# A change to a kernel

A Trainium2 kernel in raw Bass. Each change is traced through the code before it is run; then its result is given, and at the end why.

## The inputs

From the reference program:

~~~python
kernel_name = 'mk_prb_d1_jaxref_r4_e77f19'
_drawn_inputs = setup_inputs
def setup_inputs(seed: int=0):
    np.random.seed(seed)
    _w = jnp.asarray
    def _L0_attn_setup():
        import jax, jax.numpy as jnp
        import numpy as np
        EMBED_DIM = 256
        NUM_HEADS = 16
        HEAD_DIM = EMBED_DIM // NUM_HEADS
        B, T = (2, 512)
        key = jax.random.key(seed)
        kx, kqkv, kout = jax.random.split(key, 3)
        x = jax.random.normal(kx, (B, T, EMBED_DIM), dtype=jnp.float32)
        bound = 1.0 / np.sqrt(EMBED_DIM)
        w_qkv = jax.random.uniform(kqkv, (EMBED_DIM, 3 * EMBED_DIM), dtype=jnp.float32, minval=-bound, maxval=bound)
        w_out = jax.random.uniform(kout, (EMBED_DIM, EMBED_DIM), dtype=jnp.float32, minval=-bound, maxval=bound)
        return {'x': x, 'w_qkv': w_qkv, 'w_out': w_out}
    _L0_attn_in = _L0_attn_setup()
    def _L0_ffn_setup():
        import jax, jax.numpy as jnp
        import numpy as np
        B, T, D, R, E = (32, 256, 256, 64, 8)
        key = jax.random.key(seed)
        ks = jax.random.split(key, 12)
        inp = {}
        inp['x'] = jax.random.normal(ks[0], (B, T, D), dtype=jnp.float32)
        inp['base_W'] = jax.random.normal(ks[1], (D, D), dtype=jnp.float32) * (1.0 / np.sqrt(D))
        inp['base_b'] = jax.random.normal(ks[2], (D,), dtype=jnp.float32) * 0.01
        inp['disc_mu'] = jax.random.normal(ks[3], (E, D), dtype=jnp.float32) * 0.5
        inp['disc_sigma'] = jax.random.uniform(ks[4], (E, D), dtype=jnp.float32, minval=0.5, maxval=1.5)
        inp['down_W'] = jax.random.normal(ks[5], (E, D, R), dtype=jnp.float32) * (1.0 / np.sqrt(D))
        inp['down_b'] = jax.random.normal(ks[6], (E, R), dtype=jnp.float32) * 0.01
        inp['up_W'] = jax.random.normal(ks[7], (E, R, D), dtype=jnp.float32) * (1.0 / np.sqrt(R))
        inp['up_b'] = jax.random.normal(ks[8], (E, D), dtype=jnp.float32) * 0.01
        inp['conv_W'] = jax.random.normal(ks[9], (E, D, D), dtype=jnp.float32) * 0.02
        inp['conv_b'] = jax.random.normal(ks[10], (E, D), dtype=jnp.float32) * 0.01
        return inp
    _L0_ffn_in = _L0_ffn_setup()
    _d = {'L0_attn_x': _L0_attn_in['x'], 'L0_attn_w_qkv': _L0_attn_in['w_qkv'], 'L0_attn_w_out': _L0_attn_in['w_out'], 'L0_ffn_base_W': _L0_ffn_in['base_W'], 'L0_ffn_base_b': _L0_ffn_in['base_b'], 'L0_ffn_disc_mu': _L0_ffn_in['disc_mu'], 'L0_ffn_disc_sigma': _L0_ffn_in['disc_sigma'], 'L0_ffn_down_W': _L0_ffn_in['down_W'], 'L0_ffn_down_b': _L0_ffn_in['down_b'], 'L0_ffn_up_W': _L0_ffn_in['up_W'], 'L0_ffn_up_b': _L0_ffn_in['up_b'], 'L0_ffn_conv_W': _L0_ffn_in['conv_W'], 'L0_ffn_conv_b': _L0_ffn_in['conv_b']}
    _x0 = _d['L0_attn_x']
    _d['L0_attn_x'] = jax.random.normal(jax.random.fold_in(jax.random.key(seed), 1), (1, 4096, 256), dtype=_x0.dtype)
    del _x0
    return _d
def setup_inputs(seed=0):
    import zlib
    import numpy as np
    out = dict(_drawn_inputs(seed))
    spreads = {}
    factors = {'L0_attn_w_qkv': 4.749,
     'L0_attn_w_out': 4.699,
     'L0_ffn_base_b': 31.832,
     'L0_ffn_down_b': 177.226,
     'L0_ffn_up_b': 64.0,
     'L0_ffn_conv_b': 33.527}
    for name, (base, spread) in spreads.items():
        noise = np.random.default_rng([zlib.crc32(name.encode()), seed]).standard_normal(out[name].shape)
        drawn = base * np.exp(spread * noise) if base else spread * noise
        out[name] = jnp.asarray(drawn.astype(out[name].dtype))
    for name, factor in factors.items():
        out[name] = (out[name] * factor).astype(out[name].dtype)
    return out
~~~

## The kernel

This version passes the check below. Parts that the changes do not touch are left out, as marked.

~~~python
import concourse.bass as bass
from concourse import mybir
from contextlib import ExitStack
F32 = mybir.dt.float32
F16 = mybir.dt.float16
BF16 = mybir.dt.bfloat16
U32 = mybir.dt.uint32
ACT = mybir.ActivationFunctionType
ALU = mybir.AluOpType
AX = mybir.AxisListType
T = 4096
C = 256
HEADS = 16
D = C // HEADS
E = 8
R = 64
P = 128
CH = 512
NCH = T // CH
NT = CH // P
J = 4
NG = HEADS // J
NP = NG // 2
EPS = 1e-5
NEG = -3.0e38
SCALE = 0.25
DMA = 16
Q_PARTS = (0, 0, 1)
K_PARTS = (0, 1, 0)
SK = D * len(Q_PARTS)
SM = SK + 2
HALF = 64
HI = 2.0 ** 14
BOUND = 2.0 ** 9
EXPONENT = 0x7F800000
VW = D + 1
ORDER = [(qc, g) for qc in range(NCH) for g in (0, 1)] + [(qc, g) for qc in range(NCH - 1, -1, -1) for g in (2, 3)]
N_ITEMS = len(ORDER)
N_PAIRS = N_ITEMS // 2
STEPS = [NT * (qc + 1) for qc, _ in ORDER]
START = [sum(STEPS[:n]) for n in range(N_ITEMS + 1)]
N_STEPS = START[-1]
LEAD = 4
Q_SLOTS = 8
Q_LOAD = DMA * 6
Q_USE = Q_LOAD + DMA * 4
def pair_chunk(p):
    return ORDER[2 * p][0]
def plan():
    early = []
    at = [[] for _ in range(N_STEPS + 1)]
    for m, (qc, g) in enumerate(ORDER):
        units = [(m, kc, t, r) for kc in [*range(qc), None] for t in range(NT) for r in range(2)]
        first = START[m - 1] - LEAD if m else -LEAD - STEPS[0]
        steps = (START[m] - LEAD) - first
        for k, u in enumerate(units):
            s = first + k * steps // len(units)
            (early if s < 0 else at[s]).append(u)
    for p in range(N_PAIRS // 2, N_PAIRS):
        n = 2 * p + 3
        for t in range(NT):
            at[START[n] + t if n < N_ITEMS else N_STEPS].append((None, p, t, None))
    return early, at
EARLY, AT = plan()
UNITS = EARLY + [u for units in AT for u in units]
LAST_UNIT = {m: max(k for k, u in enumerate(UNITS) if u[0] == m) for m in range(N_ITEMS)}
OUT_UNIT = {(u[1], u[2]): k for k, u in enumerate(UNITS) if u[0] is None}
def wait(eng, sem, value):
    if value > 0:
        eng.wait_ge(sem, value)
class Kept:
    def __init__(self, nc, ctx):
        def sb(name, shape, dt=F32):
            return ctx.enter_context(nc.sbuf_tensor(name, shape, dt))
        self.k_low = sb("k_low", [P, HEADS // 2, T // 2], F16)
        self.q_st = sb("q_st", [P, Q_SLOTS, 2, CH], F16)
        self.v_sb = sb("v_sb", [P, T // P, HEADS, VW])
        self.w_out = sb("w_out", [P, NP, C])
        self.ident_b = sb("ident_b", [P, P], BF16)
        self.mask = sb("mask", [P, P], BF16)
        self.cexp = sb("cexp", [P, 1])
        self.k_in = [ctx.enter_context(nc.semaphore(f"k_in{c}")) for c in range(NCH)]
        self.q_in = [ctx.enter_context(nc.semaphore(f"q_in{s}")) for s in range(Q_SLOTS)]
        self.sel_in = ctx.enter_context(nc.semaphore("sel_in"))
        self.const_in = ctx.enter_context(nc.semaphore("const_in"))
        self.rest_out = [ctx.enter_context(nc.semaphore(f"rest_out{n}")) for n in range(2)]
def load_k(sp, kept, parts_d, c, into, at):
    for par in range(2):
        for r, part in enumerate(K_PARTS):
            src = parts_d[(2 + part) * C:(3 + part) * C, c * CH:(c + 1) * CH]
            row = par * HALF + r * D
            sp.dma_start(into[row:row + D, :, at:at + CH],
                         src.rearrange("(h two d) t -> two d h t", two=2, d=D)[par]).then_inc(kept.k_in[c], DMA)
def load_selectors(sp, kept, io, into):
    for par in range(2):
        row = par * HALF + SK
        sp.dma_start(into[row:row + 2, :, :].rearrange("p h t -> p (h t)"), io["selectors"])\
          .then_inc(kept.sel_in, DMA)
def load_q(sp, kept, parts_d, n):
    qc, g = ORDER[n]
    slot = n % Q_SLOTS
    for par in range(2):
        for r, part in enumerate(Q_PARTS):
            src = parts_d[part * C + g * J * D:part * C + (g + 1) * J * D, qc * CH:(qc + 1) * CH]
            row = par * HALF + r * D
            sp.dma_start(kept.q_st[row:row + D, slot, :, :],
                         src.rearrange("(h two d) t -> two d h t", two=2, d=D)[par]).then_inc(kept.q_in[slot], DMA)
def layernorm_projections(nc, io, scratch, kept):
    parts_d, rest_d = scratch
    with ExitStack() as ctx:
        def sb(name, shape, dt=F32):
            return ctx.enter_context(nc.sbuf_tensor(name, shape, dt))
        def sem(name):
            return ctx.enter_context(nc.semaphore(name))
        x_sb = sb("x_sb", [P, 3, NT, C])
        xn = sb("xn", [P, 2, NT, C])
        xnT = sb("xnT", [P, 2, T])
        wqkv = sb("wqkv", [P, 2, 3 * C])
        wbase = sb("wbase", [P, 2, C])
        ident = sb("ident", [P, P])
        ones = sb("ones", [P, P])
        ssq = sb("ssq", [P, 2])
        total = sb("total", [P, 2])
        norm = sb("norm", [P, 2])
        inverse = sb("inverse", [P, 2])
        power = sb("power", [P, 2])
        scales = sb("scales", [P, 2])
        both = sb("both", [P, 1])
        unscale = sb("unscale", [P, 1])
# ... lines 130 to 140 left out
        junk = sb("junk", [P, 2, CH], BF16)
        stage = sb("stage", [P, 4, 2, CH], F16)
        muT = sb("muT", [P, 2, E])
        sgT = sb("sgT", [P, 2, E])
# ... lines 145 to 165 left out
        tp = ctx.enter_context(nc.psum_tensor("tp", [P, 2, CH], F32))
        qk_ps = ctx.enter_context(nc.psum_tensor("qk_ps", [P, 2, CH], F32))
        vb_ps = ctx.enter_context(nc.psum_tensor("vb_ps", [P, 4, CH], F32))
# ... lines 169 to 187 left out
        lo_ready = sem("lo_ready")
        parts_out = [sem(f"parts_out{n}") for n in range(4)]
        v_psum = sem("v_psum")
        v_staged = sem("v_staged")
# ... lines 192 to 199 left out
        h_psum = sem("h_psum")
        h_ready = sem("h_ready")
        ffn_ready = sem("ffn_ready")
        ffn_added = sem("ffn_added")
        block = ctx.enter_context(nc.Block())
        def x_rows(c):
            return io["x"][c * CH:(c + 1) * CH, :].rearrange("(t p) n -> p t n", p=P)
        def x_slot(load):
            return load % 3, DMA * (load // 3 + 1)
        @block.sync
        def _(sp):
            def load_x(load):
                slot, done = x_slot(load)
                if load >= 3:
                    earlier = load - 3
                    if earlier < NCH:
                        sp.wait_ge(xn_ready, earlier + 1)
                    else:
                        sp.wait_ge(kept.rest_out[earlier % 2], DMA * ((earlier - NCH) // 2 + 1))
                wait(sp, x_in[slot], done - DMA)
                sp.dma_start(x_sb[:, slot, :, :], x_rows(load % NCH)).then_inc(x_in[slot], DMA)
            def load_expert():
                sp.wait_ge(index_ready, 1)
                expert = sp.value_load(index[0:1, 0:1], min_val=0, max_val=E - 1)
                sp.dma_start(wdown[:, :, :].rearrange("p a b -> p (a b)"),
                             io["down_W"][bass.ds(expert * P, P), :]).then_inc(expert_in, DMA)
                sp.dma_start(bdown[:, :], io["down_b"][bass.ds(expert * R, R), :]).then_inc(expert_in, DMA)
                sp.dma_start(wup[:, :, :].rearrange("p a b -> p (a b)"),
                             io["up_W"][bass.ds(expert * P, P), :]).then_inc(expert_in, DMA)
                sp.dma_start(wconv[:, :, :].rearrange("p a b -> p (a b)"),
                             io["conv_W"][bass.ds(expert * P, P), :]).then_inc(expert_in, DMA)
                sp.dma_start(brow[R:R + 1, :], io["conv_b"][bass.ds(expert, 1), :]).then_inc(expert_in, DMA)
            for c in range(3):
                load_x(c)
            for c in range(NCH):
                if c + 3 < NCH:
                    load_x(c + 3)
                for u in range(4):
                    if c == NCH - 1 and u == 0:
                        load_expert()
                        load_x(NCH)
                        load_x(NCH + 1)
                    sp.wait_ge(lo_ready, c * 4 + u + 1)
                    sp.dma_start(
                        parts_d[(u // 2) * 2 * C:(u // 2 + 1) * 2 * C, c * CH:(c + 1) * CH]
                        .rearrange("(s n) t -> n s t", s=2)[(u % 2) * P:(u % 2 + 1) * P],
                        stage[:, u, :, :]).then_inc(parts_out[u], DMA)
            sp.dma_start(kept.ident_b[:, :], io["identity_b"]).then_inc(kept.const_in, DMA)
            sp.dma_start(kept.mask[:, :], io["mask"]).then_inc(kept.const_in, DMA)
            sp.dma_start(kept.w_out[:, :, :], io["w_out"].rearrange("(g p) n -> p g n", p=P))\
              .then_inc(kept.const_in, DMA)
            load_selectors(sp, kept, io, kept.k_low)
            load_x(NCH + 2)
            for u in range(4):
                sp.wait_ge(parts_out[u], DMA * NCH)
            load_k(sp, kept, parts_d, 0, kept.k_low, 0)
            for n in range(Q_SLOTS):
                load_q(sp, kept, parts_d, n)
            for c in range(NCH):
                sp.wait_ge(ffn_added, c * NT + NT)
                sp.dma_start(rest_d[c * CH:(c + 1) * CH, :].rearrange("(t p) n -> p t n", p=P),
                             x_sb[:, x_slot(NCH + c)[0], :, :]).then_inc(kept.rest_out[c % 2], DMA)
                if c + 3 < NCH:
                    load_x(NCH + c + 3)
                if c in (1, 2, 3):
                    load_k(sp, kept, parts_d, c, kept.k_low, c * CH)
        @block.scalar
        def _(act):
            act.dma_start(wqkv[:, :, :], io["w_qkv"].rearrange("(a p) n -> p a n", p=P)).then_inc(wq_in, DMA)
            act.dma_start(ident[:, :], io["identity"]).then_inc(w_in, DMA)
            act.dma_start(wbase[:, :, :], io["base_W"].rearrange("(a p) n -> p a n", p=P)).then_inc(w_in, DMA)
            act.dma_start(muT[:, :, :], io["disc_mu"].rearrange("(a p) n -> p a n", p=P)).then_inc(w_in, DMA)
            act.dma_start(sgT[:, :, :], io["disc_sigma"].rearrange("(a p) n -> p a n", p=P)).then_inc(w_in, DMA)
            act.wait_ge(set_up, 1)
            act.dma_start(bbase[R:R + 1, :], io["base_b"]).then_inc(w_in, DMA)
            act.wait_ge(wq_in, DMA)
            for n in range(2):
                nc.scalar.activation(junk[:, :, 0:C], wqkv[:, :, n * C:(n + 1) * C], ACT.Square,
                                     accum_out=ssq[:, n:n + 1]).then_inc(ssq_ready, 1)
                act.wait_ge(ssq_ready, n + 1)
            def root(c):
                act.wait_ge(var_ready, c + 1)
                nc.scalar.activation(std[:, :], var[:, :], ACT.Sqrt).then_inc(std_ready, 1)
            def take_transposed(c):
                for h in range(2):
                    act.wait_ge(tp_ready, c * 2 + h + 1)
                    nc.scalar.activation(xnT[:, h, c * CH:(c + 1) * CH], tp[:, h, :], ACT.Copy,
                                         accum_out=sum1[:, h, c:c + 1]).then_inc(tp_copied, 1)
                    wait(act, tp_squared, c * 2 + h - 1)
                    nc.scalar.activation(junk[:, h, :], tp[:, h, :], ACT.Square,
                                         accum_out=sum2[:, h, c:c + 1]).then_inc(tp_squared, 1)
            root(0)
            act.wait_ge(total_ready, 1)
            nc.scalar.activation(norm[:, :], total[:, :], ACT.Sqrt).then_inc(norm_ready, 1)
            root(1)
            take_transposed(0)
            for c in range(NCH):
                if c + 2 < NCH:
                    root(c + 2)
                if c + 1 < NCH:
                    take_transposed(c + 1)
                for u in range(4):
                    act.wait_ge(qk_ready, c * 4 + u + 1)
                    wait(act, parts_out[u], c * DMA)
                    nc.scalar.activation(stage[:, u, 0, :], qk_ps[:, u % 2, :], ACT.Copy).then_inc(hi_ready, 1)
                for t in range(NT):
                    act.wait_ge(v_psum, c * NT + t + 1)
                    nc.scalar.activation(kept.v_sb[:, c * NT + t, :, 0:D],
                                         vb_ps[:, t % 4, 0:C].rearrange("p (h d) -> p h d", d=D),
                                         ACT.Copy).then_inc(v_staged, 1)
        @block.gpsimd
        def _(pool):
            nc.gpsimd.memset(kept.v_sb[:, :, :, D:VW], 1.0).then_inc(v_ones, 1)
        @block.vector
        def _(dve):
            v = nc.vector
            v.memset(brow[:, :], 0.0)
            v.memset(ones[:, :], 1.0)
            v.memset(hT[R:R + 1, :, :], 1.0)
            v.memset(bbase[:, :], 0.0).then_inc(set_up, 1)
            LN_STEPS = 7
            def layernorm(c):
                step = [0]
                def link(ins):
                    step[0] += 1
                    ins.then_inc(ln_step, 1)
                    dve.wait_ge(ln_step, c * LN_STEPS + step[0])
# ... lines 327 to 351 left out
                def link(ins):
                    step[0] += 1
                    ins.then_inc(scale_step, 1)
                    dve.wait_ge(scale_step, step[0])
# ... lines 356 to 372 left out
            def link(ins):
                done[0] += 1
                ins.then_inc(loss_step, 1)
                dve.wait_ge(loss_step, done[0])
# ... lines 377 to 403 left out
            def hidden(c):
                dve.wait_ge(h_psum, c + 1)
                if c >= 2:
                    dve.wait_ge(ffn_ready, (c - 1) * NT)
                v.tensor_scalar(hT[0:R, c % 2, :], qk_ps[0:R, c % 2, :], bdown[:, 0:1], 0.0,
                                ALU.add, ALU.max).then_inc(h_ready, 1)
# ... lines 410 to 420 left out
        def _(pe):
            mm = nc.tensor.matmul
            pe.wait_ge(w_in, DMA * 5)
            def transpose(c):
                pe.wait_ge(xn_ready, c + 1)
                for h in range(2):
                    wait(pe, tp_squared, c * 2 - 1 + h)
                    for t in range(NT):
                        last = nc.tensor.transpose(tp[:, h, t * P:(t + 1) * P],
                                                   xn[:, c % 2, t, h * P:(h + 1) * P], ident[:, :])
                    last.then_inc(tp_ready, 1)
            def choose():
                pe.wait_ge(mean_ready, 1)
                terms = [(m2[:, h:h + 1], iv[:, h, :]) for h in range(2)]
                terms += [(m1[:, h:h + 1], m2iv[:, h, :]) for h in range(2)]
                terms += [(ones[:, 0:1], mmiv[:, h, :]) for h in range(2)]
                for n, (a, b) in enumerate(terms):
                    last = mm(tp[0:1, 0, 0:E], a, b, start=(n == 0), stop=(n == len(terms) - 1))
                last.then_inc(loss_ready, 1)
            pe.wait_ge(set_up, 1)
            pe.wait_ge(ssq_ready, 2)
            mm(tp[:, 0, 0:2], ones[:, :], ssq[:, :], start=True, stop=True).then_inc(ssq_sum, 1)
            pe.wait_ge(total_ready, 1)
            transpose(0)
            pe.wait_ge(w_scaled, 1)
            for c in range(NCH):
                if c + 1 < NCH:
                    transpose(c + 1)
                else:
                    choose()
                pe.wait_ge(tp_copied, c * 2 + 2)
# ... lines 452 to 457 left out
                for t in range(NT):
                    wait(pe, v_staged, c * NT + t - 3)
                    at = c * CH + t * P
                    for h in range(2):
                        last = mm(vb_ps[:, t, 0:C], xnT[:, h, at:at + P], wqkv[:, h, 2 * C:3 * C],
                                  start=(h == 0), stop=(h == 1))
                    last.then_inc(v_psum, 1)
            pe.wait_ge(expert_in, DMA * 5)
            for h in range(2):
                last = mm(tp[0:R + 1, 1, 0:C], wup[:, h, :], wconv[:, h, :], start=(h == 0), stop=(h == 1))
            last.then_inc(wuc_psum, 1)
            pe.wait_ge(v_staged, NCH * NT)
            pe.wait_ge(lo_ready, NCH * 4)
            def hidden(c):
                wait(pe, h_ready, c - 1)
                for h in range(2):
                    last = mm(qk_ps[0:R, c % 2, :], wdown[:, h, :], xnT[:, h, c * CH:(c + 1) * CH],
                              start=(h == 0), stop=(h == 1))
                last.then_inc(h_psum, 1)
            hidden(0)
            pe.wait_ge(wuc_ready, 1)
            for c in range(NCH):
                if c + 1 < NCH:
                    hidden(c + 1)
                pe.wait_ge(h_ready, c + 1)
                for t in range(NT):
                    wait(pe, ffn_added, c * NT + t - 3)
                    at = c * CH + t * P
                    for h in range(2):
                        mm(vb_ps[:, t, 0:C], xnT[:, h, at:at + P], wbase[:, h, :], start=(h == 0), stop=False)
                    mm(vb_ps[:, t, 0:C], hT[:, c % 2, t * P:(t + 1) * P], wuc[:, :],
                       start=False, stop=True).then_inc(ffn_ready, 1)
def attention(nc, io, scratch, out, kept):
    parts_d, rest_d = scratch
    with ExitStack() as ctx:
        def sb(name, shape, dt=F32):
            return ctx.enter_context(nc.sbuf_tensor(name, shape, dt))
        def sem(name):
            return ctx.enter_context(nc.semaphore(name))
        q_st, v_sb, k_in, q_in = kept.q_st, kept.v_sb, kept.k_in, kept.q_in
        w_out, ident, mask = kept.w_out, kept.ident_b, kept.mask
        k_high = sb("k_high", [P, HEADS // 2, T // 2], F16)
        probs = sb("probs", [P, 2, J, CH])
        on = sb("on", [P, NCH + 2, CH])
        o_pair = sb("o_pair", [P, CH])
        o_t = sb("o_t", [P, CH])
        l_rec = sb("l_rec", [P, CH // 32])
        rest = sb("rest", [P, 2, NT, C])
        maxes = sb("maxes", [P, NCH, 2 * 2 * NT])
        negmax = sb("negmax", [P, 2 * 2 * NT])
        mparts = sb("mparts", [P, 32], F16)
        mrows = sb("mrows", [32, 2, P], F16)
        s1 = ctx.enter_context(nc.psum_tensor("s1", [P, 4, CH], F32))
        s2 = ctx.enter_context(nc.psum_tensor("s2", [P, 3, CH], F32))
        acc = ctx.enter_context(nc.psum_tensor("acc", [P, CH], F32))
        acc_clear = sem("acc_clear")
        rest_in = [sem(f"rest_in{n}") for n in range(2)]
        s1_ready = sem("s1_ready")
        s1_read = sem("s1_read")
        split_step = sem("split_step")
        m_ready = sem("m_ready")
        s2_ready = sem("s2_ready")
        exp_done = sem("exp_done")
        mask_done = sem("mask_done")
        av_done = sem("av_done")
        acc_read = sem("acc_read")
        l_ready = sem("l_ready")
        scaled = sem("scaled")
        on_ready = sem("on_ready")
        out_done = [sem(f"out_done{n}") for n in range(2)]
        block = ctx.enter_context(nc.Block())
        def k_at(rows, par, head_pair, at, n):
            k = kept.k_low if at < T // 2 else k_high
            at %= T // 2
            return k[par * HALF:par * HALF + rows, head_pair, at:at + n]
        def q_at(rows, par, n, r, at, count):
            return q_st[par * HALF:par * HALF + rows, n % Q_SLOTS, r, at:at + count]
        def on_slot(p):
            return p if p < NCH else NCH + p % 2
        def step_at(n, pos):
            qc = ORDER[n][0]
            if pos < NT:
                return qc, pos, pos * P
            return pos // NT - 1, pos % NT, 0
        @block.sync
        def _(sp):
            for c in range(2):
                sp.wait_ge(kept.rest_out[c], DMA * NCH // 2)
            load_selectors(sp, kept, io, k_high)
            for c in range(4, NCH):
                load_k(sp, kept, parts_d, c, k_high, c * CH - T // 2)
            def load_rest(p):
                qc, slot = pair_chunk(p), p % 2
                use = (p - N_PAIRS // 2) // 2
                wait(sp, out_done[slot], use * NT * DMA)
                sp.dma_start(rest[:, slot, :, :], rest_d[qc * CH:(qc + 1) * CH, :]
                             .rearrange("(t p) n -> p t n", p=P)).then_inc(rest_in[slot], DMA)
            def store(p, t):
                at = pair_chunk(p) * CH + t * P
                sp.wait_ge(s1_read, OUT_UNIT[p, t] + 1)
                sp.dma_start(out[at:at + P, :], rest[:, p % 2, t, :]).then_inc(out_done[p % 2], DMA)
            def place_maxima(m):
                sp.wait_ge(m_ready, m + 1)
                for par in range(2):
                    for part in range(2):
                        row = par * HALF + SK + part
                        base = (part * 2 + par) * 8
                        sp.dma_start(q_st[row:row + 1, m % Q_SLOTS, :, :].rearrange("p r (t n) -> p (r t) n", t=NT),
                                     mrows[base:base + 8, m % 2, :]).then_inc(q_in[m % Q_SLOTS], DMA)
            def follow(units, k):
                for u in units:
                    if u[0] is None:
                        store(u[1], u[2])
                    elif LAST_UNIT[u[0]] == k:
                        place_maxima(u[0])
                    k += 1
                return k
            load_rest(N_PAIRS // 2)
            load_rest(N_PAIRS // 2 + 1)
            k = follow(EARLY, 0)
            for n in range(N_ITEMS):
                for pos in range(STEPS[n]):
                    k = follow(AT[START[n] + pos], k)
                    if pos == 0 and n and n + Q_SLOTS - 1 < N_ITEMS:
                        sp.wait_ge(s2_ready, START[n] * 4)
                        load_q(sp, kept, parts_d, n + Q_SLOTS - 1)
                p = (n - 3) // 2
                if n % 2 and N_PAIRS // 2 <= p and p + 2 < N_PAIRS:
                    load_rest(p + 2)
            follow(AT[N_STEPS], k)
            for n in range(2):
                sp.wait_ge(out_done[n], N_PAIRS // 4 * NT * DMA)
        @block.tensor
        def _(pe):
            mm = nc.tensor.matmul
            def maxima(k, m, kc, t, r):
                qc, g = ORDER[m]
                slot = 2 * (k % 2)
                n = P * (t + 1) if kc is None else CH
                at = (qc if kc is None else kc) * CH
                pe.wait_ge(q_in[m % Q_SLOTS], m // Q_SLOTS * Q_USE + Q_LOAD)
                pe.wait_ge(k_in[at // CH], DMA * 6)
                wait(pe, s1_read, k - 1)
                for par in range(2):
                    last = mm(s1[:, slot + par, 0:n], q_at(SK, par, m, r, t * P, P),
                              k_at(SK, par, 2 * g + r, at, n), start=True, stop=kc is not None)
                if kc is None:
                    for par in range(2):
                        last = mm(s1[:, slot + par, n - P:n], ident[:, :], mask[:, :], start=False, stop=True)
                last.then_inc(s1_ready, 1)
            def project(k, p, t):
                slot = 2 * (k % 2)
                pe.wait_ge(on_ready, p + 1)
                wait(pe, s1_read, k - 1)
                first = pair_chunk(p)
                for i, at in enumerate((on_slot(first), on_slot(p))):
                    last = mm(s1[:, slot, 0:C], on[:, at, t * P:(t + 1) * P], w_out[:, i, :],
                              start=(i == 0), stop=(i == 1))
                last.then_inc(s1_ready, 1)
            def unit(k, u):
                if u[0] is None:
                    project(k, u[1], u[2])
                else:
                    maxima(k, *u)
            def scores(n, pos, r):
                qc, g = ORDER[n]
                kc, i, q0 = step_at(n, pos)
                e = (START[n] + pos) * J + 2 * r
                wait(pe, exp_done, e - 1)
                for par in range(2):
                    mm(s2[:, (e + par) % 3, q0:CH], k_at(SM, par, 2 * g + r, kc * CH + i * P, P),
                       q_at(SM, par, n, r, q0, CH - q0), start=True, stop=True).then_inc(s2_ready, 1)
            def weigh(n, pos):
                _, g = ORDER[n]
                mu = START[n] + pos
                kc, i, q0 = step_at(n, pos)
                if pos < NT:
                    pe.wait_ge(mask_done, n * NT + pos + 1)
                else:
                    pe.wait_ge(exp_done, (mu + 1) * J)
                if pos == 0:
                    wait(pe, acc_read, n)
                for j in range(J):
                    last = mm(acc[32 * j:32 * j + VW, q0:CH], v_sb[:, kc * NT + i, g * J + j, :],
                              probs[:, mu % 2, j, q0:CH], start=(pos == 0), stop=(pos == STEPS[n] - 1),
                              tile_position=(0, 32 * j))
                last.then_inc(av_done, 1)
            pe.wait_ge(kept.const_in, DMA * 3)
            pe.wait_ge(kept.sel_in, DMA * 4)
            pe.wait_ge(acc_clear, 1)
            k = 0
            for u in EARLY:
                unit(k, u)
                k += 1
            before = None
            for n in range(N_ITEMS):
                pe.wait_ge(q_in[n % Q_SLOTS], (n // Q_SLOTS + 1) * Q_USE)
                for pos in range(STEPS[n]):
                    units = AT[START[n] + pos]
                    scores(n, pos, 0)
                    for u in units[:1]:
                        unit(k, u)
                        k += 1
                    scores(n, pos, 1)
                    if before:
                        weigh(*before)
                    before = n, pos
                    for u in units[1:]:
                        unit(k, u)
                        k += 1
            weigh(*before)
            for u in AT[N_STEPS]:
                unit(k, u)
                k += 1
        @block.scalar
        def _(act):
            scale = act.alloc_register("score_scale")
            act.reg_load(scale, kept.cexp[0:1, 0:1].bitcast(U32))
            for n in range(N_ITEMS):
                for pos in range(STEPS[n]):
                    mu = START[n] + pos
                    q0 = step_at(n, pos)[2]
                    wait(act, av_done, mu - 1)
                    for j in range(J):
                        e = mu * J + j
                        act.wait_ge(s2_ready, e + 1)
                        nc.scalar.activation(probs[:, mu % 2, j, q0:CH], s2[:, e % 3, q0:CH], ACT.Exp,
                                             scale=scale).then_inc(exp_done, 1)
        @block.gpsimd
        def _(pool):
            def normalise(n):
                pool.wait_ge(l_ready, n + 1)
                wait(pool, on_ready, n // 2)
                dst = o_pair[:, :].rearrange("p (b h d) -> p b h d", h=2, d=D)[:, :, n % 2, :]
                o = o_t[:, :].rearrange("p (b c) -> p b c", c=32)[:, :, 0:D]
                nc.gpsimd.tensor_tensor(dst, o, l_rec[:, :].unsqueeze(2).broadcast_to([P, CH // 32, D]),
                                        ALU.mult).then_inc(scaled, 1)
            for n in range(N_ITEMS):
                for i in range(NT):
                    mu = START[n] + i
                    pool.wait_ge(exp_done, (mu + 1) * J)
                    sq = probs[:, mu % 2, :, i * P:(i + 1) * P]
                    nc.gpsimd.affine_select(out=sq, in_=sq, compare_op=ALU.is_ge, fill=0.0, base=0,
                                            pattern=[[0, J], [1, P]], channel_multiplier=-1)\
                        .then_inc(mask_done, 1)
                    if i == 2 and n:
                        normalise(n - 1)
            normalise(N_ITEMS - 1)
        @block.vector
        def _(dve):
            v = nc.vector
            SPLIT_STEPS = 3
            def maxima(k, m, kc, t, r):
                slot = 2 * (k % 2)
                n = P * (t + 1) if kc is None else CH
                row = ORDER[m][0] if kc is None else kc
                dst = maxes[:, row, :].rearrange("p (par c) -> p par c", par=2)[:, :, r * NT + t]
                dve.wait_ge(s1_ready, k + 1)
                v.tensor_reduce(out=dst, in_=s1[:, slot:slot + 2, 0:n], axis=AX.X, op=ALU.max).then_inc(s1_read, 1)
            def add_projection(k, p, t):
                slot = 2 * (k % 2)
                if t == 0:
                    dve.wait_ge(rest_in[p % 2], ((p - N_PAIRS // 2) // 2 + 1) * DMA)
                dve.wait_ge(s1_ready, k + 1)
                v.tensor_tensor(rest[:, p % 2, t, :], s1[:, slot, 0:C], rest[:, p % 2, t, :], ALU.add)\
                    .then_inc(s1_read, 1)
            def split_maxima(m):
                done = [0]
                def link(ins):
                    done[0] += 1
                    ins.then_inc(split_step, 1)
                    dve.wait_ge(split_step, m * SPLIT_STEPS + done[0])
                qc = ORDER[m][0]
                dve.wait_ge(s1_read, LAST_UNIT[m] + 1)
                wait(dve, m_ready, m)
                link(v.tensor_reduce(out=negmax[:, :], in_=maxes[:, 0:qc + 1, :].rearrange("p k c -> p c k"),
                                     axis=AX.X, op=ALU.max, negate=True))
                link(v.tensor_scalar(mparts[:, 0:16], negmax[:, :], 1.0 / HI, None, ALU.mult))
                link(v.scalar_tensor_tensor(mparts[:, 16:32], mparts[:, 0:16], -HI, negmax[:, :],
                                            op0=ALU.mult, op1=ALU.add))
                assert done[0] == SPLIT_STEPS
                if m >= 2:
                    dve.wait_ge(q_in[(m - 2) % Q_SLOTS], ((m - 2) // Q_SLOTS + 1) * Q_USE)
                for b in range(4):
                    last = v.transpose(mrows[:, m % 2, 32 * b:32 * b + 32], mparts[32 * b:32 * b + 32, :])
                last.then_inc(m_ready, 1)
            def take_acc(n):
                dve.wait_ge(av_done, START[n + 1])
                wait(dve, scaled, n)
                v.transpose(o_t[:, :], acc[:, :]).then_inc(acc_read, 1)
            def invert_sums(n):
                dve.wait_ge(acc_read, n + 1)
                v.reciprocal(l_rec[:, :], o_t[:, :].rearrange("p (b c) -> p b c", c=32)[:, :, D]).then_inc(l_ready, 1)
            def put_back(p):
                dve.wait_ge(scaled, 2 * p + 2)
                if p >= NCH + 2:
                    dve.wait_ge(s1_ready, OUT_UNIT[p - 2, NT - 1] + 1)
                v.transpose(on[:, on_slot(p), :], o_pair[:, :]).then_inc(on_ready, 1)
            def follow(units, k):
                for u in units:
                    if u[0] is None:
                        add_projection(k, u[1], u[2])
                    else:
                        maxima(k, *u)
                        if LAST_UNIT[u[0]] == k:
                            split_maxima(u[0])
                    k += 1
                return k
            v.memset(acc[:, :], 0.0).then_inc(acc_clear, 1)
            k = follow(EARLY, 0)
            for n in range(N_ITEMS):
                for pos in range(STEPS[n]):
                    if n:
                        if pos == 1:
                            take_acc(n - 1)
                        if pos == 2:
                            invert_sums(n - 1)
                        if pos == 3 and n % 2 == 0:
                            put_back(n // 2 - 1)
                    k = follow(AT[START[n] + pos], k)
            take_acc(N_ITEMS - 1)
            invert_sums(N_ITEMS - 1)
            put_back(N_PAIRS - 1)
            follow(AT[N_STEPS], k)
def build(nc, io, out):
    parts_d = nc.dram_tensor("qk_parts", (4 * C, T), F16).ap()
    rest_d = nc.dram_tensor("rest_scratch", (T, C), F32).ap()
    scratch = (parts_d, rest_d)
    with ExitStack() as ctx:
        kept = Kept(nc, ctx)
        layernorm_projections(nc, io, scratch, kept)
        attention(nc, io, scratch, out, kept)
def kernel(**inputs):
    import ml_dtypes
    import numpy as np
    import concourse.bacc as bacc
    from concourse.bass_utils import run_bass_kernel_spmd
    def halves(w):
        return w.reshape(E, 2, P, -1).transpose(0, 2, 1, 3).reshape(E * P, -1)
    a = {k.replace("L0_ffn_", "").replace("L0_attn_", ""): np.asarray(v) for k, v in inputs.items()}
    up = np.concatenate([a["up_W"].transpose(0, 2, 1), a["up_b"][:, :, None]], axis=2)
    w_out = a["w_out"].reshape(NP, 2, J, D, C).transpose(0, 2, 1, 3, 4)
    selectors = np.ones((2, HEADS // 2 * T // 2), np.float16)
    selectors[0] = HI
    mask = np.zeros((P, P), ml_dtypes.bfloat16)
    mask[np.triu_indices(P, 1)] = NEG
    arrays = {
        "x": a["x"].reshape(T, C),
        "w_qkv": a["w_qkv"],
        "w_out": w_out.reshape(NP * P, C),
        "base_W": a["base_W"].T,
        "base_b": a["base_b"].reshape(1, C),
        "disc_mu": a["disc_mu"].T,
        "disc_sigma": a["disc_sigma"].T,
        "down_W": halves(a["down_W"]),
        "down_b": a["down_b"].reshape(E * R, 1),
        "up_W": halves(up),
        "conv_W": halves(a["conv_W"].transpose(0, 2, 1)),
        "conv_b": a["conv_b"],
        "identity": np.eye(P, dtype=np.float32),
        "identity_b": np.eye(P, dtype=ml_dtypes.bfloat16),
        "mask": mask,
        "selectors": selectors,
    }
    arrays = {k: np.ascontiguousarray(v) for k, v in arrays.items()}
    nc = bacc.Bacc("TRN2", target_bir_lowering=False, num_devices=1)
    io = {k: nc.dram_tensor(f"in_{k}", v.shape, mybir.dt.from_np(v.dtype), kind="ExternalInput").ap()
          for k, v in arrays.items()}
    out = nc.dram_tensor("out_0", (T, C), F32, kind="ExternalOutput").ap()
    build(nc, io, out)
    r = run_bass_kernel_spmd(nc, [{f"in_{k}": v for k, v in arrays.items()}], core_ids=[0])
    return r.results[0]["out_0"].reshape(1, T, C)
~~~

## The check

Each version is built for the chip and then run in the instruction-level simulator with its race detector on. The run must end, and the outputs must be finite and agree with the reference within bounds. A version can fail by a data race, a semaphore race, a deadlock, NaN or inf, wrong values, a read of memory that it has not written, or a refusal by the build. The simulator fills memory that was never written with NaN and refuses most reads of bytes that still belong to an earlier tile.

## Change 1, to the kernel above

~~~diff
--- before.py
+++ after.py
@@ -72,7 +72,7 @@
     def __init__(self, nc, ctx):
         def sb(name, shape, dt=F32):
             return ctx.enter_context(nc.sbuf_tensor(name, shape, dt))
-        self.k_low = sb("k_low", [P, HEADS // 2, T // 2], F16)
+        self.k_st = sb("k_st", [P, HEADS // 2, T], F16)
         self.q_st = sb("q_st", [P, Q_SLOTS, 2, CH], F16)
         self.v_sb = sb("v_sb", [P, T // P, HEADS, VW])
         self.w_out = sb("w_out", [P, NP, C])
@@ -84,17 +84,17 @@
         self.sel_in = ctx.enter_context(nc.semaphore("sel_in"))
         self.const_in = ctx.enter_context(nc.semaphore("const_in"))
         self.rest_out = [ctx.enter_context(nc.semaphore(f"rest_out{n}")) for n in range(2)]
-def load_k(sp, kept, parts_d, c, into, at):
+def load_k(sp, kept, parts_d, c):
     for par in range(2):
         for r, part in enumerate(K_PARTS):
             src = parts_d[(2 + part) * C:(3 + part) * C, c * CH:(c + 1) * CH]
             row = par * HALF + r * D
-            sp.dma_start(into[row:row + D, :, at:at + CH],
+            sp.dma_start(kept.k_st[row:row + D, :, c * CH:(c + 1) * CH],
                          src.rearrange("(h two d) t -> two d h t", two=2, d=D)[par]).then_inc(kept.k_in[c], DMA)
-def load_selectors(sp, kept, io, into):
+def load_selectors(sp, kept, io):
     for par in range(2):
         row = par * HALF + SK
-        sp.dma_start(into[row:row + 2, :, :].rearrange("p h t -> p (h t)"), io["selectors"])\
+        sp.dma_start(kept.k_st[row:row + 2, :, :].rearrange("p h t -> p (h t)"), io["selectors"])\
           .then_inc(kept.sel_in, DMA)
 def load_q(sp, kept, parts_d, n):
     qc, g = ORDER[n]
@@ -229,8 +229,16 @@
                 sp.dma_start(wconv[:, :, :].rearrange("p a b -> p (a b)"),
                              io["conv_W"][bass.ds(expert * P, P), :]).then_inc(expert_in, DMA)
                 sp.dma_start(brow[R:R + 1, :], io["conv_b"][bass.ds(expert, 1), :]).then_inc(expert_in, DMA)
+            def load_parts(c):
+                for u in range(4):
+                    sp.wait_ge(parts_out[u], DMA * (c + 1))
+                load_k(sp, kept, parts_d, c)
+                for n in range(Q_SLOTS):
+                    if ORDER[n][0] == c:
+                        load_q(sp, kept, parts_d, n)
             for c in range(3):
                 load_x(c)
+            load_selectors(sp, kept, io)
             for c in range(NCH):
                 if c + 3 < NCH:
                     load_x(c + 3)
@@ -239,30 +247,27 @@
                         load_expert()
                         load_x(NCH)
                         load_x(NCH + 1)
+                        load_x(NCH + 2)
                     sp.wait_ge(lo_ready, c * 4 + u + 1)
                     sp.dma_start(
                         parts_d[(u // 2) * 2 * C:(u // 2 + 1) * 2 * C, c * CH:(c + 1) * CH]
                         .rearrange("(s n) t -> n s t", s=2)[(u % 2) * P:(u % 2 + 1) * P],
                         stage[:, u, :, :]).then_inc(parts_out[u], DMA)
-            sp.dma_start(kept.ident_b[:, :], io["identity_b"]).then_inc(kept.const_in, DMA)
-            sp.dma_start(kept.mask[:, :], io["mask"]).then_inc(kept.const_in, DMA)
-            sp.dma_start(kept.w_out[:, :, :], io["w_out"].rearrange("(g p) n -> p g n", p=P))\
-              .then_inc(kept.const_in, DMA)
-            load_selectors(sp, kept, io, kept.k_low)
-            load_x(NCH + 2)
-            for u in range(4):
-                sp.wait_ge(parts_out[u], DMA * NCH)
-            load_k(sp, kept, parts_d, 0, kept.k_low, 0)
-            for n in range(Q_SLOTS):
-                load_q(sp, kept, parts_d, n)
+                if c == 1:
+                    sp.dma_start(kept.ident_b[:, :], io["identity_b"]).then_inc(kept.const_in, DMA)
+                    sp.dma_start(kept.mask[:, :], io["mask"]).then_inc(kept.const_in, DMA)
+                    sp.dma_start(kept.w_out[:, :, :], io["w_out"].rearrange("(g p) n -> p g n", p=P))\
+                      .then_inc(kept.const_in, DMA)
+                if c:
+                    load_parts(c - 1)
             for c in range(NCH):
                 sp.wait_ge(ffn_added, c * NT + NT)
                 sp.dma_start(rest_d[c * CH:(c + 1) * CH, :].rearrange("(t p) n -> p t n", p=P),
                              x_sb[:, x_slot(NCH + c)[0], :, :]).then_inc(kept.rest_out[c % 2], DMA)
                 if c + 3 < NCH:
                     load_x(NCH + c + 3)
-                if c in (1, 2, 3):
-                    load_k(sp, kept, parts_d, c, kept.k_low, c * CH)
+                if c == 0:
+                    load_parts(NCH - 1)
         @block.scalar
         def _(act):
             act.dma_start(wqkv[:, :, :], io["w_qkv"].rearrange("(a p) n -> p a n", p=P)).then_inc(wq_in, DMA)
@@ -496,7 +501,6 @@
             return ctx.enter_context(nc.semaphore(name))
         q_st, v_sb, k_in, q_in = kept.q_st, kept.v_sb, kept.k_in, kept.q_in
         w_out, ident, mask = kept.w_out, kept.ident_b, kept.mask
-        k_high = sb("k_high", [P, HEADS // 2, T // 2], F16)
         probs = sb("probs", [P, 2, J, CH])
         on = sb("on", [P, NCH + 2, CH])
         o_pair = sb("o_pair", [P, CH])
@@ -527,9 +531,7 @@
         out_done = [sem(f"out_done{n}") for n in range(2)]
         block = ctx.enter_context(nc.Block())
         def k_at(rows, par, head_pair, at, n):
-            k = kept.k_low if at < T // 2 else k_high
-            at %= T // 2
-            return k[par * HALF:par * HALF + rows, head_pair, at:at + n]
+            return kept.k_st[par * HALF:par * HALF + rows, head_pair, at:at + n]
         def q_at(rows, par, n, r, at, count):
             return q_st[par * HALF:par * HALF + rows, n % Q_SLOTS, r, at:at + count]
         def on_slot(p):
@@ -541,11 +543,6 @@
             return pos // NT - 1, pos % NT, 0
         @block.sync
         def _(sp):
-            for c in range(2):
-                sp.wait_ge(kept.rest_out[c], DMA * NCH // 2)
-            load_selectors(sp, kept, io, k_high)
-            for c in range(4, NCH):
-                load_k(sp, kept, parts_d, c, k_high, c * CH - T // 2)
             def load_rest(p):
                 qc, slot = pair_chunk(p), p % 2
                 use = (p - N_PAIRS // 2) // 2
@@ -572,9 +569,11 @@
                         place_maxima(u[0])
                     k += 1
                 return k
+            k = follow(EARLY, 0)
+            for c in range(2):
+                sp.wait_ge(kept.rest_out[c], DMA * NCH // 2)
             load_rest(N_PAIRS // 2)
             load_rest(N_PAIRS // 2 + 1)
-            k = follow(EARLY, 0)
             for n in range(N_ITEMS):
                 for pos in range(STEPS[n]):
                     k = follow(AT[START[n] + pos], k)
@@ -643,7 +642,7 @@
                               tile_position=(0, 32 * j))
                 last.then_inc(av_done, 1)
             pe.wait_ge(kept.const_in, DMA * 3)
-            pe.wait_ge(kept.sel_in, DMA * 4)
+            pe.wait_ge(kept.sel_in, DMA * 2)
             pe.wait_ge(acc_clear, 1)
             k = 0
             for u in EARLY:
@@ -653,18 +652,14 @@
             for n in range(N_ITEMS):
                 pe.wait_ge(q_in[n % Q_SLOTS], (n // Q_SLOTS + 1) * Q_USE)
                 for pos in range(STEPS[n]):
-                    units = AT[START[n] + pos]
                     scores(n, pos, 0)
-                    for u in units[:1]:
+                    for u in AT[START[n] + pos]:
                         unit(k, u)
                         k += 1
                     scores(n, pos, 1)
                     if before:
                         weigh(*before)
                     before = n, pos
-                    for u in units[1:]:
-                        unit(k, u)
-                        k += 1
             weigh(*before)
             for u in AT[N_STEPS]:
                 unit(k, u)
@@ -797,7 +792,7 @@
     a = {k.replace("L0_ffn_", "").replace("L0_attn_", ""): np.asarray(v) for k, v in inputs.items()}
     up = np.concatenate([a["up_W"].transpose(0, 2, 1), a["up_b"][:, :, None]], axis=2)
     w_out = a["w_out"].reshape(NP, 2, J, D, C).transpose(0, 2, 1, 3, 4)
-    selectors = np.ones((2, HEADS // 2 * T // 2), np.float16)
+    selectors = np.ones((2, HEADS // 2 * T), np.float16)
     selectors[0] = HI
     mask = np.zeros((P, P), ml_dtypes.bfloat16)
     mask[np.triu_indices(P, 1)] = NEG
~~~

### Trace

1. Hunks in diff order.
 - `k_low` becomes `k_st` [P, 8, 4096] F16, 64 KiB per partition, held through both phases.
 - `load_k` and `load_selectors` write only `k_st`; the latter runs once, 2 DMAs on `sel_in`.
 - `load_parts(c)` waits on `parts_out[u]`, loads K chunk c, and loads the q items of chunk c below 8.
 - Selectors, constants and `load_x(NCH + 2)` are issued earlier.
 - `load_parts(c - 1)` runs in the chunk loop and `load_parts(7)` after the first rest store.
 - `k_high` is gone, so `probs` is attention's first SBUF tensor. `k_at` no longer chooses a half.
 - Attention's sync block starts with `follow(EARLY, 0)`; the two `rest_out` waits come after it.
 - `sel_in` is awaited at 32. All PE units now sit between the two score halves.
 - The host's selectors are [2, 32768].

2. Space. Kept: 65536 + 16384 (`q_st`) + 34816 (`v_sb`) + 2048 + 256 + 256 + 4 = 119300 bytes. The printed first-phase tensors are `x_sb` 12288, `xn` 8192, `xnT` 32768, `wqkv` 6144, `wbase` 2048, `ident` and `ones` 1024, `junk` 2048, `stage` 8192 and small ones, near 72.9 KB. The unprinted `wdown`, `wup`, `wconv`, `hT`, `brow`, `bbase`, `wuc` come to about 10 KB by their uses. That gives roughly 202.4 KB against about 212,800 bytes usable, plus declarations left out. The exact total cannot be formed. Attention adds 16384 + 20480 + 2048 + 2048 + 8192 and about 1.2 KB, which fits.

3. Who writes each byte of `k_st` before it is read? For each parity, rows `par*64 + 0..47` come from three loads per chunk, and rows 48 and 49 from the selectors over all 4096 columns. Two loads give `sel_in` 32, matching `DMA * 2`. Each chunk gives `k_in[c]` six increments of 16, matching `DMA * 6` in `maxima`. `scores` reads a chunk only after a maxima unit on the same PE has waited for it. Host row length 8 * 4096 = 32768 matches `p (h t)`. All bytes have writers.

4. Can `load_parts` read `parts_d` before it is stored, or meet a count with a mixture? In the trip c=1, `load_parts(0)` waits for 16 on each `parts_out[u]` while the chunk 1 store may be in flight. Before that store, ACT ran `wait(act, parts_out[u], c * DMA)` with c=1 and wrote `stage[:, u, 0, :]`. The line that produces `lo_ready` is left out, but the wait for it is printed and it is the low half of that same stage. Hence store 0 was complete before store 1 was issued. At c=4, `load_parts(3)` needs 64, already reached by the same chain. `load_parts(7)` needs 128, after all stores. DRAM columns of chunk c-1 and chunk c are disjoint. Nothing fails here.

5. Queries: n=0,1 belong to chunk 0, n=2,3 to 1, 4,5 to 2, 6,7 to 3, so `load_parts(0..3)` fills all eight slots once, 96 counts each. `Q_LOAD` agrees. Rows 48 and 49 come from `place_maxima`.

6. `load_x(10)`: slot 1, `earlier` = 7, so it waits `xn_ready` 8 and then `x_in[1]` at 48. The reader of load 7 is layernorm(7), which signals `xn_ready`. The layernorm body is partly left out. `load_expert` above it already waits for the index, which depends on all chunks' sums, so no new cycle appears.

7. PE order. Could putting units before `scores(n, pos, 1)` make a cycle? At pos 1 the vector first does `take_acc(n-1)`, needing `av_done` START[n]; that `weigh` ran in pos 0. At pos 2 `invert_sums` needs only `acc_read`. At pos 3 `put_back` needs `scaled`, which the pool gives after mask i=2, which needs the Exps of step START[n]+2; both score halves of that step were issued in pos 2, and its Exps need `av_done` START[n]+1, given by `weigh(n, 0)` in pos 1. `weigh(n,0)` needs `acc_read` n, from `take_acc` before the vector's units of pos 1. Projections at START[2p+3]+t need `on_ready` p+1, given at item 2p+2, pos 3. No cycle.

8. DRAM `rest_d`: `load_rest` still comes after both `rest_out` waits at 64. Four stores per parity give 64. That reader is ordered.

9. What does `probs` now lie on? The first phase's tensors leave with their ExitStack, and its first tensor after `kept` is `x_sb`, 12288 bytes. The first attention tensor was `k_high`, 32768 bytes, which covered all of `x_sb`, and its DMA writes followed the `rest_out` waits. Now the first is `probs`, 16384 bytes, covering the same 12288. Slot 0 of `x_sb` is bytes 0..4095 of that area.

10. Who still reads `x_sb` when attention starts? The stores into `rest_d` read `x_sb[:, x_slot(NCH + c)[0], :, :]`: c=5 has load 13, slot 1; c=6 load 14, slot 2; c=7 load 15, slot 0. The last wait on `rest_out` inside the phase is in `load_x(15)`, for `earlier` 12: `rest_out[0]` at 48, covering c=0, 2, 4. Load 14 waited for c=1 and 3. The stores for c=5, 6 and 7 are issued but never awaited in this phase. The end of the block lines up the engines; no printed line makes it wait for a DMA. The Trainium skill's DMA page makes the completion semaphore the ordering available for dependent DMAs and says placing them on the same queue is no substitute.

11. Does the new wait stand before the first `probs` write? EARLY: item 0 gives 8 units at steps -8..-5 and item 1 gives 8 at -4..-1, so all 16 are early. In sync's `follow(EARLY, 0)`, k=7 is `LAST_UNIT[0]`, so `place_maxima(0)` sends four DMAs and `q_in[0]` reaches 96 + 64 = 160 = `Q_USE`. This is ahead of the `rest_out` waits. PE passes `pe.wait_ge(q_in[0], 160)` and issues `scores(0, 0, 0)`; ACT waits only for `s2_ready` 1 (`av_done` value is -1, skipped) and writes `probs[:, 0, 0, 0:512]`, bytes 0..2047. Those are in slot 0, the source of store c=7. j=2 and 3 write 4096..8191, slot 1; mu=1 writes over slot 2, the source of store c=6.

12. Is there another chain from `rest_out` to that Exp? PE waits on `const_in`, `sel_in`, `acc_clear`, `q_in[0]`, `q_in[1]`, `k_in[0]` and `s1_read`; the vector on `s1_ready` and its own steps; sync on `m_ready`. None follows completion of store 5, 6 or 7. The maxima rows' DMAs are later on the same queue, but the DMA page says completion is not FIFO per issuing engine. Simulated time probably separates them, since sixteen reductions come first, yet that orders nothing.

13. Weighing: the K layout, the semaphore counts and the PE reordering close. Space is moderately close and cannot be fully summed. The open fault is the ACT write of `probs` over `x_sb` while the last rest stores may still read it, provided the allocator reuses the released area from its start. The forecast is a data race, with a space refusal a distant second.

Verdict before the run: it fails with a data race (chance of passing: 22 in 100).

### Result

The version failed with a data race.

~~~text
RaceCondition: Single-core race (core 0)
WRITE(probs) without proper synchronization with prior op READ(x_sb) that updates rest_out1 to 64, but this WRITE only waited on rest_out1 >= 32. The prior op is SDMA packets on HWDGE queue of SP (qSPDynamicHW) engines 0,1,2,3,4,5,6,7,8,9,10,11,12,13,14,15 (#161 on engine 0).
Prior Instruction I-343 :  SP DMACopy wait:S[ffn_added]>=32 out=[dt.float32@rest_scratch_set+917504:[[256, 128], [32768, 4], [1, 256]]] in=[dt.float32@x_sb_set:[[3072, 128], [256, 4], [1, 256]]] queue=qSPDynamicHW mode=Copy oob_is_err=True cce_op=AluOpType.bypass single_packet=False ant_dge_precooked=True  update:S[rest_out1]+=16
Current Instruction I-14726 : ACT Activation wait:S[s2_ready]>=1 out=[dt.float32@probs_set:[[4096, 128], [1, 512]]] in=[dt.float32@s2_set:[[1536, 128], [1, 512]], 0, R[Activation_score_scale], 0] func=ActivationFunctionType.Exp  update:S[exp_done]++1
~~~

## Trying a fix

Steps 9 to 12 already found this fault. The message's write is ACT's first `probs` activation, waiting `s2_ready` 1; the prior read is store c=7 from `x_sb`, which takes `rest_out1` to 64, while the write is ordered only after 32. ACT needs its own waits on both stores' semaphores.

~~~diff
--- before.py
+++ after.py
@@ -667,4 +667,6 @@
         @block.scalar
         def _(act):
+            for c in range(2):
+                act.wait_ge(kept.rest_out[c], DMA * NCH // 2)
             scale = act.alloc_register("score_scale")
             act.reg_load(scale, kept.cexp[0:1, 0:1].bitcast(U32))
~~~

Each `rest_out` semaphore receives four increments of 16, so 64 covers every store out of `x_sb`, and ACT writes no `probs` byte before both waits. The pool writes `probs` only after Exps. The stores were issued in the first phase, so no cycle arises, and sync still orders `rest_d`. No space changes. The remaining risk is a second fault hidden behind this early stop, in the reordered PE units or another reused area; the trace's counts speak against it. Chance of passing: 90 in 100.

The patched version passed the check.

The pass confirms that ACT's two waits close the race; the patched version was not run on a chip. It cures the fault and keeps every line of the change. With it no Exp starts before all rest stores finish. "ACT needs its own waits" is too strong: moving sync's `rest_out` waits above `k = follow(EARLY, 0)` would order the Exp through `q_in[0]`, not run.

## Why change 1 failed

The deciding rule is the Trainium skill's DMA page: the completion semaphore shows that a DMA has finished, and queue order does not. Before the change `k_high` covered `x_sb`, and sync waited for both full counts before filling it. A chip could be harmed too, storing exponentials in place of the FFN rest, though timing may often hide it (not run).

The trace in hindsight. Steps 9 to 11 decided it: the overlay, the unawaited stores of c=5, 6 and 7, and an Exp reachable before the `rest_out` waits. The message names exactly the slot 0 pair of step 11.

One slip is in step 12's "sixteen reductions come first". Unit k=15 waits for `s1_read` 14, so only 14 are ordered before the first scores. The conclusion is unaffected.

Step 2's space total and steps 4 and 6 leaned on left-out lines. The result shows that the build accepted the tensors, so the space doubt is settled. The message bears out the reuse assumed in steps 9 and 13: the first write of `probs` meets slot 0 of `x_sb`. The patched version passes with the K layout and PE order unchanged, which supports steps 3 to 7 in the simulator.

To carry over. When a change alters which tensor lies on released SBUF, find the tensor that now lies on the old bytes, and check that its writes there are ordered after every earlier access to them. For an engine's write after a DMA, a wait for the DMA's full count gives that order, and it may stand on another engine if a chain of semaphores leads from it to the write.
